# A change to a kernel

A Trainium2 kernel in raw Bass. Each change is traced through the code before it is run; then its result is given, and at the end why.

## The inputs

From the reference program:

~~~python
kernel_name = 'mk_macaron_d2_jaxref_r8_4e11c7'
~~~

The reference program's inputs, by name, type and shape:

~~~text
L0_attn_hidden_states: float32 [1, 1024, 512]
L0_attn_w_qkv: float32 [768, 512]
L0_attn_b_qkv: float32 [768]
L0_attn_w_dense: float32 [512, 512]
L0_attn_b_dense: float32 [512]
L0_ffn_gate_w: float32 [16, 512]
L0_ffn_bias: float32 [16]
L0_ffn_Wg: float32 [16, 256, 512]
L0_ffn_Wu: float32 [16, 256, 512]
L0_ffn_Wd: float32 [16, 512, 256]
L0_ffn_Sg: float32 [256, 512]
L0_ffn_Su: float32 [256, 512]
L0_ffn_Sd: float32 [512, 256]
L1_attn_Wqkv: float32 [512, 384]
L1_attn_bqkv: float32 [384]
L1_attn_Wo: float32 [128, 512]
L1_attn_bo: float32 [512]
L1_ffn_up: float32 [16, 32, 128]
L1_ffn_down: float32 [16, 128, 32]
L1_ffn_perm: int32 [512]
~~~

## The kernel

This version passes the check below. Parts that the changes do not touch are left out, as marked.

~~~python
from contextlib import ExitStack
import concourse.bass as bass
from concourse import mybir
ALU = mybir.AluOpType
ACT = mybir.ActivationFunctionType
AX = mybir.AxisListType
F32 = mybir.dt.float32
F32R = mybir.dt.float32r
BF16 = mybir.dt.bfloat16
I32 = mybir.dt.int32
U32 = mybir.dt.uint32
P = 128
S = 1024
H = 512
T = S // P
KT = H // P
CH = 512
NCH = S // CH
EPS = 1e-5
E = 16
# ... lines 21 to 34 left out
ROUTE_COLS = 2 * T - 1 + TOPK + E
# ... lines 36 to 53 left out
    def load_x(self, sp, rows, more=None):
# ... lines 55 to 112 left out
    def __init__(self, sem, name="norm"):
# ... lines 114 to 122 left out
def transpose_tile(m, pe, nm, bank, t, ready=True):
# ... lines 124 to 145 left out
def some(count):
    return not isinstance(count, int) or count > 0
def moe_layer(m, name):
# ... lines 149 to 151 left out
    with ExitStack() as ctx:
        def sb(what, shape, dt=F32):
            return ctx.enter_context(nc.sbuf_tensor(f"{name}_{what}", shape, dt))
        def sem(what):
            return m.semaphore(f"{name}_{what}")
# ... lines 157 to 174 left out
        with ExitStack() as part:
            def sb(what, shape, dt=F32):
                return part.enter_context(nc.sbuf_tensor(f"{name}_{what}", shape, dt))
            def pb(what, shape, dt=F32):
                return part.enter_context(nc.psum_tensor(f"{name}_{what}", shape, dt))
# ... lines 180 to 188 left out
            consts = sb("consts", [P, ROUTE_COLS])
# ... lines 190 to 196 left out
            mask = sb("mask", [P, T, E], BF16)
# ... lines 198 to 201 left out
            before = sb("before", [P, P], BF16)
# ... lines 203 to 206 left out
            first = sb("first", [P, E])
# ... lines 208 to 512 left out
def routed_blocks(m, name, sem, xn_rows, acc_rows, raw, raw_in, load_raw, down_w,
                  silu, z, zt_hi, zt_lo, token_of, expert_of, raw_at, first_of):
    nc = m.nc
    with ExitStack() as ctx:
        def sb(what, shape, dt=F32):
            return ctx.enter_context(nc.sbuf_tensor(f"{name}_{what}", shape, dt))
        def pb(what, shape, dt=F32):
            return ctx.enter_context(nc.psum_tensor(f"{name}_{what}", shape, dt))
# ... lines 521 to 643 left out
        def _(act):
            def step(b, c):
# ... lines 646 to 671 left out
                if there(b + 2):
# ... lines 673 to 675 left out
                    ks, tokens = halves(s)
# ... lines 677 to 684 left out
        def _(dve):
            def step(b, c):
# ... lines 687 to 703 left out
                if there(b + 2):
                    ks, tokens = halves(s)
# ... lines 706 to 714 left out
def butterfly_layer(m, name, out):
# ... lines 716 to 718 left out
    TC = CH // P
    with ExitStack() as ctx:
        def sb(what, shape, dt=F32):
            return ctx.enter_context(nc.sbuf_tensor(f"{name}_{what}", shape, dt))
        def pb(what, shape, dt=F32):
            return ctx.enter_context(nc.psum_tensor(f"{name}_{what}", shape, dt))
        def sem(what):
            return m.semaphore(f"{name}_{what}")
# ... lines 727 to 754 left out
        def _(sp):
            sp.dma_start(perm_row_i[:, :], m.dram["perm"].rearrange("(a h) -> a h", a=1).broadcast_to([P, H])).then_inc(perm_in, 16)
            sp.dma_start(perm_col_i[:, :], m.dram["perm_col"]).then_inc(perm_in, 16)
            sp.dma_start(index_row[:, :], m.dram["index_row"].rearrange("(a h) -> a h", a=1).broadcast_to([P, H])).then_inc(perm_in, 16)
            sp.dma_start(index_col[:, :], m.dram["index_col"]).then_inc(perm_in, 16)
            sp.dma_start(up[:, :, :], m.dram["up"]).then_inc(w_in, 16)
            sp.dma_start(down[:, :, :], m.dram["down"]).then_inc(w_in, 16)
# ... lines 762 to 778 left out
        def _(pe):
# ... lines 780 to 789 left out
            def outputs(n):
# ... lines 791 to 793 left out
                pe.wait_ge(d_lo_done, (t // TC + 1) * KT)
# ... lines 795 to 833 left out
        def _(act):
            for t in range(T):
                hi_tile(m, act, nm, dn[t % 2], t)
            for u in range(UNITS + 1):
# ... lines 838 to 843 left out
                if u >= 1:
                    c, j = divmod(u - 1, KT)
                    act.wait_ge(dn_done, u)
                    nc.scalar.copy(d_hi[:, j, c * CH:(c + 1) * CH], dn[(u - 1) % 2][:, :]).then_inc(d_hi_done, 1)
        @block.vector
        def _(dve):
            def read(n):
# ... lines 851 to 854 left out
                else:
                    t = n - UNITS
                    nc.vector.scalar_tensor_tensor(out=m.x[:, t, :], in0=io[n % 2][:, :], scalar=0.5, in1=m.x[:, t, :],
                                                   op0=ALU.mult, op1=ALU.add).then_inc(io_read, 1)
# ... lines 859 to 868 left out
            for u in range(UNITS + 1):
# ... lines 870 to 872 left out
                if u >= 1:
                    c, j = divmod(u - 1, KT)
                    dve.wait_ge(d_hi_done, u)
                    nc.vector.tensor_tensor(d_lo[:, j, c * CH:(c + 1) * CH], dn[(u - 1) % 2][:, :],
                                            d_hi[:, j, c * CH:(c + 1) * CH].bitcast(F32), ALU.subtract).then_inc(d_lo_done, 1)
            for n in range(UNITS + TC, UNITS + T):
                read(n)
def full_attention_layer(m, name):
# ... lines 881 to 883 left out
    with ExitStack() as ctx:
        def sb(what, shape, dt=F32):
            return ctx.enter_context(nc.sbuf_tensor(f"{name}_{what}", shape, dt))
        def pb(what, shape, dt=F32):
            return ctx.enter_context(nc.psum_tensor(f"{name}_{what}", shape, dt))
        def sem(what):
            return m.semaphore(f"{name}_{what}")
# ... lines 891 to 903 left out
        top = sb("top", [P, T])
# ... lines 905 to 907 left out
        prob = [sb(f"prob{s}", [P, S]) for s in range(2)]
# ... lines 909 to 912 left out
        sc = [pb(f"sc{s}", [P, S]) for s in range(2)]
# ... lines 914 to 920 left out
        sc_done, top_done, bias_done, prob_done = sem("sc_done"), sem("top_done"), sem("bias_done"), sem("prob_done")
        pt_done, pt_hi_done, pt_lo_done = sem("pt_done"), sem("pt_hi_done"), sem("pt_lo_done")
        inv_done = sem("inv_done")
        TC = CH // P
# ... lines 925 to 927 left out
        def _(sp):
            sp.dma_start(w_raw[:, :, :], m.dram["w1_qkv"]).then_inc(w_in, 16)
            sp.dma_start(wo_raw[:, :], m.dram["w1_out"]).then_inc(w_in, 16)
            sp.dma_start(b_qkv[:, :], m.dram["b1_qkv"]).then_inc(b_in, 16)
            sp.dma_start(b_out[:, :], m.dram["b1_out"].rearrange("(a h) -> a h", a=1).broadcast_to([P, H])).then_inc(b_in, 16)
            m.clear_stale(sp)
        @block.gpsimd
        def _(pool):
            rstd_gpsimd(m, pool, nm)
            pool.wait_ge(w_half, 2)
            nc.gpsimd.tensor_tensor(w_lo[:, :, :], w_raw[:, :, :], w_hi[:, :, :].bitcast(F32), ALU.subtract).then_inc(w_ready, 1)
            nc.gpsimd.tensor_tensor(wo_lo[:, :], wo_raw[:, :], wo_hi[:, :].bitcast(F32), ALU.subtract).then_inc(w_ready, 1)
# ... lines 940 to 944 left out
        def _(pe):
# ... lines 946 to 956 left out
            def scores(t):
# ... lines 958 to 964 left out
                last.then_inc(sc_done, 1)
# ... lines 966 to 973 left out
            def attend(c):
                pe.wait_ge(pt_lo_done, NCH * TC * (c + 1))
# ... lines 976 to 1001 left out
        def _(act):
            for t in range(T):
                hi_tile(m, act, nm, sc[t % 2][:, 0:CH], t)
                if t == 1:
                    act.wait_ge(w_in, 32)
                    nc.scalar.copy(w_hi[:, :, :], w_raw[:, :, :]).then_inc(w_half, 1)
                if t == 2:
                    nc.scalar.copy(wo_hi[:, :], wo_raw[:, :]).then_inc(w_half, 1)
# ... lines 1010 to 1024 left out
            def upper(t):
                for c in range(NCH):
                    act.wait_ge(pt_done, NCH * t + c + 1)
                    nc.scalar.copy(pt_hi[:, c * TC:(c + 1) * TC, t * P:(t + 1) * P],
                                   pt[:, c * CH:(c + 1) * CH].rearrange("p (k c) -> p k c", k=TC)).then_inc(pt_hi_done, 1)
            act.wait_ge(vt_done, 1)
            nc.scalar.copy(v_hi[:, :], pt[:, :]).then_inc(v_hi_done, 1)
# ... lines 1032 to 1036 left out
            for c in range(NCH):
                act.wait_ge(pj_done, PROJ + c + 1)
                nc.scalar.copy(o_hi[:, c * CH:(c + 1) * CH], pj[c][:, :]).then_inc(o_hi_done, 1)
        @block.vector
        def _(dve):
            normalise_vector(m, dve, nm, lambda t: lo_tile(m, dve, nm, sc[t % 2][:, 0:CH], t))
            for u in range(2 * NCH):
# ... lines 1044 to 1046 left out
                nc.vector.scalar_tensor_tensor(out=qk_lo[a][:, cols], in0=pj[u % 2][:, :], scalar=b_qkv[:, a:a + 1],
                                               in1=qk_hi[a][:, cols].bitcast(F32), op0=ALU.add, op1=ALU.subtract).then_inc(qk_read, 1)
            def maximum(t):
                dve.wait_ge(sc_done, t + 1)
                nc.vector.tensor_reduce(top[:, t:t + 1], sc[t % 2][:, :], AX.X, ALU.max).then_inc(top_done, 1)
                dve.wait_ge(top_done, t + 1)
                nc.vector.tensor_scalar(bias[:, t:t + 1], top[:, t:t + 1], -SCALE, None, ALU.mult).then_inc(bias_done, 1)
            def lower(t):
                cols = slice(t * P, (t + 1) * P)
                for c in range(NCH):
                    dve.wait_ge(pt_hi_done, NCH * t + c + 1)
                    keys = slice(c * TC, (c + 1) * TC)
                    nc.vector.tensor_tensor(pt_lo[:, keys, cols], pt[:, c * CH:(c + 1) * CH].rearrange("p (k c) -> p k c", k=TC),
                                            pt_hi[:, keys, cols].bitcast(F32), ALU.subtract).then_inc(pt_lo_done, 1)
            maximum(0)
            dve.wait_ge(v_hi_done, 1)
            nc.vector.tensor_tensor(v_lo[:, :], pt[:, :], v_hi[:, :].bitcast(F32), ALU.subtract).then_inc(v_lo_done, 1)
# ... lines 1064 to 1069 left out
            for c in range(NCH):
                dve.wait_ge(o_hi_done, c + 1)
                cols = slice(c * CH, (c + 1) * CH)
                nc.vector.tensor_tensor(o_lo[:, cols], pj[c][:, :], o_hi[:, cols].bitcast(F32), ALU.subtract).then_inc(o_read, 1)
            dve.wait_ge(inv_done, 1)
            dve.wait_ge(x_biased, 1)
            for t in range(T):
                dve.wait_ge(pj_done, PROJ + NCH + t + 1)
                nc.vector.scalar_tensor_tensor(out=m.x[:, t, :], in0=pj[t % 2][:, :], scalar=inv_total[:, t:t + 1],
                                               in1=m.x[:, t, :], op0=ALU.mult, op1=ALU.add).then_inc(x_done, 1)
                next_stats(m, dve, x_done, t + 1, t)
def causal_attention_layer(m, name):
    nc = m.nc
    HD, KV, QPK = 16, 8, 4
# ... lines 1084 to 1086 left out
    Q_PART = (0, 0, 1, 0, 1, 2)
    K_PART = (0, 1, 0, 2, 1, 0)
    STACK = len(Q_PART) * HD
    MROWS = 3
    with ExitStack() as outer:
        def sem(what):
            return m.semaphore(f"{name}_{what}")
        parts_dram = nc.dram_tensor(f"{name}_parts", [3, QK_ROWS, S], BF16, kind="Internal").ap()
        v_all = outer.enter_context(nc.sbuf_tensor(f"{name}_v_all", [P, T, KV, 2 * HD], F32))
        ks = outer.enter_context(nc.sbuf_tensor(f"{name}_ks", [P, KV * S], BF16))
        with ExitStack() as ctx:
            def sb(what, shape, dt=F32):
                return ctx.enter_context(nc.sbuf_tensor(f"{name}_{what}", shape, dt))
            def pb(what, shape, dt=F32):
                return ctx.enter_context(nc.psum_tensor(f"{name}_{what}", shape, dt))
# ... lines 1102 to 1134 left out
            with nc.Block() as block:
                @block.sync
                def _(sp):
                    sp.dma_start(w_raw[:, :, :], m.dram["w_qkv"]).then_inc(w_in, 16)
                    sp.dma_start(swap_raw[:, :], m.dram["swap"]).then_inc(w_in, 16)
                    sp.dma_start(b_qkv[:, :], m.dram["b_qkv"]).then_inc(c_in, 16)
                    sp.dma_start(cos[:, :], m.dram["cos"]).then_inc(c_in, 16)
                    sp.dma_start(sin[:, :], m.dram["sin"]).then_inc(c_in, 16)
# ... lines 1143 to 1153 left out
                def _(pool):
                    rstd_gpsimd(m, pool, nm)
                    nc.gpsimd.memset(v_all[:, :, :, :], 0.0).then_inc(v_init, 1)
                    for k in range(KT):
                        pool.wait_ge(w_half, k + 1)
                        nc.gpsimd.tensor_tensor(w_lo[:, k, :], w_raw[:, k, :], w_hi[:, k, :].bitcast(F32),
                                                ALU.subtract).then_inc(w_ready, 1)
                    pool.wait_ge(v_init, 1)
                    nc.gpsimd.memset(v_all[:, :, :, HD:HD + 1], 1.0).then_inc(v_init, 1)
                    pool.wait_ge(v_init, 2)
                    nc.gpsimd.memset(ks[STACK:STACK + MROWS, :], 1.0).then_inc(v_init, 1)
                    pool.wait_ge(v_init, 3)
                    for n in range(UNITS + 3):
# ... lines 1167 to 1173 left out
                        if n - 2 in number:
# ... lines 1175 to 1178 left out
                            nc.gpsimd.tensor_tensor(rest[r % 2][:, :], turned[r % 2][:, :], part[r % NPB][:, 0, :],
                                                    ALU.subtract).then_inc(rest_done, 1)
                @block.tensor
                def _(pe):
# ... lines 1183 to 1187 left out
                    for n in range(UNITS + 1):
# ... lines 1189 to 1206 left out
                        elif n == V_UNITS[1]:
                            pe.wait_ge(v_read, NCH)
                            for t in range(T):
                                last = nc.tensor.transpose(xp[t * P // CH][:, t * P % CH:t * P % CH + P],
                                                           vt[:, t * P:(t + 1) * P], m.ident[:, :])
                            last.then_inc(vt_done, 1)
                @block.scalar
                def _(act):
                    for t in range(T):
                        hi_tile(m, act, nm, xp[t % 2], t)
                        if 1 <= t <= KT:
                            if t == 1:
                                act.wait_ge(w_in, 32)
                            nc.scalar.copy(w_hi[:, t - 1, :], w_raw[:, t - 1, :]).then_inc(w_half, 1)
                    nc.scalar.copy(swap[:, :], swap_raw[:, :]).then_inc(w_half, 1)
                    act.wait_ge(c_in, 48)
                    for n in range(UNITS + 4):
# ... lines 1224 to 1235 left out
                        if n - 2 in number:
# ... lines 1237 to 1240 left out
                            nc.scalar.copy(part[r % NPB][:, 0, :], turned[r % 2][:, :]).then_inc(p1_done, 1)
                        if n - 3 in number:
                            r = number[n - 3]
                            act.wait_ge(rest_done, r + 1)
                            nc.scalar.copy(part[r % NPB][:, 1, :], rest[r % 2][:, :]).then_inc(p2_done, 1)
                @block.vector
                def _(dve):
                    normalise_vector(m, dve, nm, lambda t: lo_tile(m, dve, nm, xp[t % 2], t))
                    dve.wait_ge(c_in, 48)
                    for n in range(UNITS + 4):
                        j, c = divmod(n, NCH)
                        cols = slice(c * CH, (c + 1) * CH)
                        if n in number:
                            r = number[n]
                            dve.wait_ge(hi_done, r + 1)
                            nc.vector.scalar_tensor_tensor(out=q_lo[r % 2][:, :], in0=pj[n % 2][:, :], scalar=b_qkv[:, j:j + 1],
                                                           in1=q_hi[r % 2][:, :].bitcast(F32), op0=ALU.add,
                                                           op1=ALU.subtract).then_inc(lo_done, 1)
                            if r >= 2:
                                dve.wait_ge(turned_done, r - 1)
                            nc.vector.scalar_tensor_tensor(out=with_cos[r % 2][:, :], in0=pj[n % 2][:, :],
                                                           scalar=b_qkv[:, j:j + 1], in1=cos[:, cols], op0=ALU.add,
                                                           op1=ALU.mult).then_inc(cos_done, 1)
                        if n - 1 in number:
# ... lines 1265 to 1267 left out
                            nc.vector.tensor_tensor(with_sin[r % 2][:, :], rot[r % 2][:, :], sin[:, c * CH:(c + 1) * CH],
                                                    ALU.mult).then_inc(sin_done, 1)
                        if n - 3 in number:
                            r = number[n - 3]
                            dve.wait_ge(p2_done, r + 1)
                            nc.vector.tensor_tensor(part[r % NPB][:, 2, :], rest[r % 2][:, :], part[r % NPB][:, 1, :],
                                                    ALU.subtract).then_inc(p3_done, 1)
                        if n == V_UNITS[1] + 1:
                            dve.wait_ge(vt_done, 1)
                            dve.wait_ge(v_init, 2)
                            for c in range(NCH):
                                nc.vector.tensor_copy(v_all[:, c * (CH // P):(c + 1) * (CH // P), :, 0:HD],
                                                      xp[c][:, :].rearrange("p (t g d) -> p t g d", t=CH // P, g=KV)).then_inc(v_done, 1)
        with ExitStack() as ctx:
            def sb(what, shape, dt=F32):
                return ctx.enter_context(nc.sbuf_tensor(f"{name}_{what}", shape, dt))
            def pb(what, shape, dt=F32):
                return ctx.enter_context(nc.psum_tensor(f"{name}_{what}", shape, dt))
            BANKS = 3
            QG = QPK * S
# ... lines 1288 to 1296 stand in the diff
            best = sb("best", [P, TC, QPK])
            neg = sb("neg", [P, TC, QPK])
            left = sb("left", [P, TC, QPK])
            neg_parts = [sb(f"neg_parts{h}", [P, TC, MROWS, QPK], BF16) for h in range(NCH)]
            neg_turned = [sb(f"neg_turned{h}", [MROWS * QPK, CH], BF16) for h in range(NCH)]
            prob = [sb(f"prob{s}", [P, QPK, CH]) for s in range(2)]
            out_t = sb("out_t", [P, CH])
            inv = sb("inv", [P, TC, QPK])
            sc = [pb(f"sc{s}", [P, CH]) for s in range(BANKS)]
            mx = [pb(f"mx{s}", [P, CH]) for s in range(BANKS)]
            po = pb("po", [P, CH])
            small = pb("small", [P, 2 * CH], BF16)
            small_f = small[:, :].bitcast(F32)
            c_in2, consts, stack_in, first_q_in = sem("c_in2"), sem("consts"), sem("stack_in"), sem("first_q_in")
            mx_done, mx_read, neg_chain, neg_done, neg_turn, neg_read = (
# ... lines 1312 to 1317 stand in the diff
            HALF0 = sum(t < TC for t, _, _ in MAX_UNITS)
            STEPS = [(0, kb) for kb in range(TC)] + [(1, half * TC + kb) for kb in range(TC) for half in range(2)]
# ... lines 1320 to 1326 stand in the diff
                def _(sp):
                    def load(g):
                        for a in range(len(Q_PART)):
                            rows = slice(a * HD, (a + 1) * HD)
                            sp.dma_start(ks[rows, bass.ds(g * S, S)],
                                         parts_dram[K_PART[a], bass.ds(g * HD, HD), :]).then_inc(stack_in, 16)
                            sp.dma_start(qs[rows, bass.ds(g * QG, QG)].rearrange("d (h s) -> d h s", h=QPK),
                                         parts_dram[Q_PART[a], bass.ds(g * (QPK * HD) + KV * HD, QPK * HD), :].rearrange(
                                             "(h d) s -> d h s", h=QPK)).then_inc(stack_in, 16)
                    for a in range(len(Q_PART)):
                        sp.dma_start(ks[a * HD:(a + 1) * HD, 0:S], parts_dram[K_PART[a], 0:HD, :]).then_inc(stack_in, 16)
                    with sp.Fori(1, KV) as g:
                        sp.wait_ge(stack_in, g * (16 * LOADS) - 16 * LOADS // 2)
# ... lines 1340 to 1365 stand in the diff
                        t, kc, h = MAX_UNITS[i]
                        mu = gn * NMU + i
                        if i == 0:
                            pe.wait_ge(stack_in, gn * (16 * LOADS) + 16 * LOADS // 2)
                            if isinstance(gn, int):
                                pe.wait_ge(first_q_in, 16 * LOADS // 2)
                        if some(mu - (BANKS - 1)):
                            pe.wait_ge(mx_read, mu - (BANKS - 1))
                        w = min(CH, (t + 1) * P - kc * CH)
                        diagonal = t * P < (kc + 1) * CH
                        at = gn * QG + (h * S + t * P)
                        last = nc.tensor.matmul(mx[i % BANKS][:, 0:w], qs[0:STACK, bass.ds(at, P)],
                                                ks[0:STACK, bass.ds(gn * S + kc * CH, w)], start=True, stop=not diagonal)
                        if diagonal:
                            last = nc.tensor.matmul(mx[i % BANKS][:, w - P:w], ident[:, :], mask_qk[:, :], start=False, stop=True)
                        last.then_inc(mx_done, 1)
                    def turn_maxima(gn, h):
                        pe.wait_ge(neg_done, gn * NCH + h + 1)
                        if not isinstance(gn, int) or gn * NCH + h >= 1:
                            pe.wait_ge(neg_read, gn * NCH + h)
                        for u in range(TC):
                            last = nc.tensor.transpose(small[0:MROWS * QPK, u * P:(u + 1) * P],
                                                       neg_parts[h][:, u, :, :].rearrange("p a h -> p (a h)"), ident[:, :])
                        last.then_inc(neg_turn, 1)
                    def scores(g, u, h):
# ... lines 1391 to 1407 stand in the diff
                            pe.wait_ge(po_read, g * NCH + (c + 1))
                        o = max(0, kb * P - c * CH)
                        for h in range(QPK):
                            last = nc.tensor.matmul(po[2 * HD * h:2 * HD * (h + 1), o:CH], v_now[:, kb, :],
                                                    prob[u % 2][:, h, o:CH], start=(kb == 0), stop=(kb == (c + 1) * TC - 1))
                        last.then_inc(pv_done, 1)
                    def turn_output(g, c):
                        pe.wait_ge(po_read, g * NCH + (c + 2))
                        for u in range(TC):
                            last = nc.tensor.transpose(small_f[:, u * P:(u + 1) * P], out_t[:, u * P:(u + 1) * P], m.ident[:, :])
                        last.then_inc(out_turn, 1)
                    def group(g, first, more):
                        for u in range(NS):
                            if u == 0 or u == C0:
                                pe.wait_ge(neg_in[STEPS[u][0]], g * (16 * MROWS) + 16 * MROWS)
                            for h in range(QPK):
                                scores(g, u, h)
                                if more:
                                    maximum(g + 1, UPS * u + h)
                                if h == 2 and u >= 1:
# ... lines 1428 to 1437 stand in the diff
                                pe.wait_ge(ctx_done, g * NCH + 1)
                                turn_maxima(g + 1, 0)
# ... lines 1440 to 1449 stand in the diff
                            turn_maxima(0, 0)
                    turn_maxima(0, 1)
                    group(0, True, True)
                    with pe.Fori(1, KV - 1) as g:
                        group(g, False, True)
                    group(KV - 1, False, False)
                    values(KV - 1, NS - 1)
                    pe.wait_ge(ctx_done, KV * NCH)
                    turn_output(KV - 1, 1)
                @block.scalar
                def _(act):
                    def read_maxima(gn, h):
                        act.wait_ge(neg_turn, gn * NCH + h + 1)
# ... lines 1463 to 1468 stand in the diff
                            o = max(0, kb * P - c * CH)
                            if some(g * NS + u):
                                act.wait_ge(pv_done, g * NS + u)
                            for h in range(QPK):
# ... lines 1473 to 1483 stand in the diff
                                          "(h d) s -> d h s", h=QPK)).then_inc(first_q_in, 16)
                    nc.scalar.activation(warm[:, :], m.ident[0:1, 0:1], ACT.Exp).then_inc(exp_done, BANKS)
                    for h in range(NCH):
                        read_maxima(0, h)
                    group(0, True, True)
# ... lines 1489 to 1531 stand in the diff
                        nc.vector.reciprocal(inv[:, :, :], o[:, :, :, HD]).then_inc(inv_done, 1)
                        dve.wait_ge(inv_done, g * NCH + c + 1)
                        nc.vector.tensor_tensor(m.xn[:, c * TC:(c + 1) * TC, bass.ds(g * (QPK * HD), QPK * HD)].rearrange(
                            "p t (h d) -> p t h d", h=QPK), o[:, :, :, 0:HD],
                            inv[:, :, :].unsqueeze(3).broadcast_to([P, TC, QPK, HD]), ALU.mult).then_inc(ctx_done, 1)
# ... lines 1537 to 1574 stand in the diff
                return ctx.enter_context(nc.sbuf_tensor(f"{name}_{what}", shape, dt))
            def pb(what, shape, dt=F32):
                return ctx.enter_context(nc.psum_tensor(f"{name}_{what}", shape, dt))
            wd_raw = sb("wd_raw", [P, KT, H])
            wd_hi = sb("wd_hi", [P, KT, H], F32R)
            wd_lo = sb("wd_lo", [P, KT, H], F32R)
            b_out = sb("b_out", [P, H])
            xp = [pb(f"xpd{s}", [P, CH]) for s in range(2)]
            yp = [pb(f"yp{s}", [P, CH]) for s in range(2)]
            cm = NormSems(sem, "ctx")
            wd_in, wd_half, wd_ready, x_biased, y_done, x_done = (
                sem("wd_in"), sem("wd_half"), sem("wd_ready"), sem("x_biased"), sem("y_done"), sem("x_done"))
            with nc.Block() as block:
                @block.sync
                def _(sp):
                    sp.dma_start(wd_raw[:, :, :], m.dram["w_dense"]).then_inc(wd_in, 16)
                    sp.dma_start(b_out[:, :], m.dram["b_dense"].rearrange("(a h) -> a h", a=1).broadcast_to([P, H])).then_inc(wd_in, 16)
                @block.gpsimd
                def _(pool):
                    pool.wait_ge(wd_half, 1)
                    nc.gpsimd.tensor_tensor(wd_lo[:, :, :], wd_raw[:, :, :], wd_hi[:, :, :].bitcast(F32),
                                            ALU.subtract).then_inc(wd_ready, 1)
# ... lines 1597 to 1611 left out
                def _(act):
# ... lines 1613 to 1615 left out
                    nc.scalar.copy(wd_hi[:, :, :], wd_raw[:, :, :]).then_inc(wd_half, 1)
# ... lines 1617 to 1627 left out
def program(nc, m_in, out, stages):
# ... lines 1629 to 1634 left out
    m.dram = m_in
    layers = {"moe": moe_layer, "causal": causal_attention_layer, "full": full_attention_layer}
    with ExitStack() as ctx:
        def sb(what, shape, dt=F32):
            return ctx.enter_context(nc.sbuf_tensor(what, shape, dt))
# ... lines 1640 to 1643 left out
        m.ident = sb("ident", [P, P])
# ... lines 1645 to 1654 left out
        with nc.Block() as block:
# ... lines 1656 to 1660 left out
            def _(sp):
                sp.dma_start(m.ident[:, :], m.dram["identity"]).then_inc(ident_in, 16)
                m.load_x(sp, m.dram["hidden"])
                sp.wait_ge(ident_in, 16)
        m.have_stats = False
        for n, stage in enumerate(stages):
# ... lines 1667 to 1673 left out
def layout(inputs):
    import numpy as np
    f = np.ascontiguousarray
    i = {k: np.asarray(v) for k, v in inputs.items()}
# ... lines 1678 to 1681 left out
    gate = np.concatenate([i["L0_ffn_Sg"][None], i["L0_ffn_Wg"]])
    up = np.concatenate([i["L0_ffn_Su"][None], i["L0_ffn_Wu"]])
    down = np.concatenate([i["L0_ffn_Sd"][None], i["L0_ffn_Wd"]])
    gu = np.concatenate([gate, up], axis=1).transpose(0, 2, 1)
    d["w_gu"] = f(gu.reshape(NE, KT, P, 2 * FI).transpose(0, 2, 1, 3).reshape(NE, P, GU_COLS))
    d["w_down"] = f(down.transpose(0, 2, 1).reshape(NE, IT, P, H).transpose(0, 2, 1, 3).reshape(NE, P, IT * H))
    router = np.zeros((H, P), np.float32)
# ... lines 1689 to 1694 left out
    w = np.concatenate([w[:, qpk].reshape(-1, H), w[:, :qpk].reshape(-1, H), w[:, qpk + 1].reshape(-1, H)])
    b = np.concatenate([b[:, qpk].reshape(-1), b[:, :qpk].reshape(-1), b[:, qpk + 1].reshape(-1)])
# ... lines 1697 to 1706 left out
    d["b1_qkv"] = f(i["L1_attn_bqkv"].reshape(-1, P).T)
    d["b1_out"] = f(i["L1_attn_bo"])
    d["identity"] = np.eye(P, dtype=np.float32)
    lower = (np.arange(E)[None, :] < np.arange(E)[:, None]).astype(np.float32)
    d["tie"] = f(np.broadcast_to(lower.reshape(1, -1), (P, E * E)))
    raw_at = np.arange(E) % RAW * W_COLS
    d["route"] = np.concatenate([P * np.arange(1, T), P * np.arange(T) - S, np.arange(TOPK),
                                 np.diff(raw_at, prepend=0)]).astype(np.float32)
    d["index_row"] = np.arange(H, dtype=np.float32)
    d["index_col"] = f(np.arange(H, dtype=np.float32).reshape(KT, P).T)
    inv_freq = np.float32(1) / np.power(np.float32(1e6), np.arange(0, hd, 2, dtype=np.float32) / np.float32(hd))
    angle = inv_freq.astype(np.float32)[:, None] * np.arange(S, dtype=np.float32)[None, :]
    d["cos"] = f(np.tile(np.cos(angle), (2 * P // hd, 1)).astype(np.float32))
    d["sin"] = f(np.tile(np.sin(angle), (2 * P // hd, 1)).astype(np.float32))
    swap = np.zeros((P, P), np.float32)
    for o in range(P):
        if o % hd < hd // 2:
            swap[o + hd // 2, o] = -1
        else:
# ... lines 1726 to 1732 stand in the diff
    import concourse.bacc as _bacc
    from concourse import mybir as _mybir
    from concourse.bass_utils import run_bass_kernel_spmd as _run
    nc = _bacc.Bacc("TRN2", target_bir_lowering=False, num_devices=1)
    arrays, aps = {}, {}
    for name, a in layout(inputs).items():
        arrays[f"in_{name}"] = a
        aps[name] = nc.dram_tensor(f"in_{name}", a.shape, _mybir.dt.from_np(a.dtype), kind="ExternalInput").ap()
    out = nc.dram_tensor("out", (S, H), _mybir.dt.from_np(_np.dtype("float32")), kind="ExternalOutput").ap()
    program(nc, aps, out, STAGES)
    r = _run(nc, [arrays], core_ids=[0])
    return r.results[0]["out"].reshape(1, S, H)
~~~

## The check

Each version is built for the chip and then run in the instruction-level simulator with its race detector on. The run must end, and the outputs must be finite and agree with the reference within bounds. A version can fail by a data race, a semaphore race, a deadlock, NaN or inf, wrong values, a read of memory that it has not written, or a refusal by the build. The simulator fills memory that was never written with NaN and refuses most reads of bytes that still belong to an earlier tile. The race detector takes semaphore waits and drains, with what follows from them, as order. Queue order serves between TensorE's matmuls and transposes, except in the row-tile case below; on another engine it does not order a compute instruction's write after an earlier compute instruction's read, whatever the distance. It also counts as data races, when nothing orders them, two engines on one PSUM bank and 32-partition quadrant, reads included; two matmuls from different row tiles of one tiling mode into one bank and quadrant; and two Pool instructions in which different Q7 cores both read or both write the same 16 partitions, the cores being counted from each operand's start partition. A wait on an engine's compute instruction covers its earlier compute instructions. Most reads of SBUF or PSUM bytes last written under another tensor's name are refused, padding included.

## Change 1, to the kernel above

~~~diff
--- before.py
+++ after.py
@@ -1288,9 +1288,8 @@
             TC = CH // P
             qs = sb("qs", [P, HEADS * S], BF16)
             v_now = sb("v_now", [P, T, 2 * HD])
-            masks = sb("masks", [P, 2, P])
+            later = sb("later", [P, P])
             mask_qk = sb("mask_qk", [P, P], BF16)
-            mask_kq = sb("mask_kq", [P, P], BF16)
             ident = sb("ident", [P, P], BF16)
             warm = sb("warm", [1, 1])
             top = sb("top", [P, NCH, T, QPK])
@@ -1312,6 +1311,7 @@
                 sem("mx_done"), sem("mx_read"), sem("neg_chain"), sem("neg_done"), sem("neg_turn"), sem("neg_read"))
             neg_in = [m.gpsimd_dma_semaphore(f"neg_in{h}", KV * MROWS * 16)[0] for h in range(NCH)]
             sc_done, exp_done, v_ready, pv_done = sem("sc_done"), sem("exp_done"), sem("v_ready"), sem("pv_done")
+            masked, best_done = sem("masked"), sem("best_done")
             po_read, out_turn, inv_done, ctx_done = sem("po_read"), sem("out_turn"), sem("inv_done"), sem("ctx_done")
             MAX_UNITS = [(t, kc, h) for t in range(T) for h in range(QPK) for kc in range(t * P // CH + 1)]
             NMU = len(MAX_UNITS)
@@ -1320,7 +1320,8 @@
             NS = len(STEPS)
             UPS = NMU // NS
             C0 = TC
-            NEG_OPS = (4, 5)
+            NEG_OPS = (4, 4)
+            DIAGONAL = [u for u, (c, kb) in enumerate(STEPS) if kb >= c * TC]
             LOADS = 2 * len(Q_PART)
             with nc.Block() as block:
                 @block.sync
@@ -1340,26 +1341,66 @@
                         load(g)
                 @block.gpsimd
                 def _(pool):
+                    def split_maxima(gn, h):
+                        base = gn * sum(NEG_OPS) + sum(NEG_OPS[:h])
+                        k = 0
+                        if h:
+                            pool.wait_ge(best_done, gn + 1)
+                            source = best[:, :, :]
+                        else:
+                            pool.wait_ge(mx_read, gn * NMU + HALF0)
+                            source = top[:, 0, 0:TC, :]
+                        nc.gpsimd.tensor_scalar(neg[:, :, :], source, -1.0, None, ALU.mult).then_inc(neg_chain, 1)
+                        k += 1
+                        pool.wait_ge(neg_chain, base + k)
+                        if some(gn * NCH + h - 1):
+                            pool.wait_ge(neg_turn, gn * NCH + h - 1)
+                        nc.gpsimd.tensor_copy(neg_parts[h][:, :, 0, :], neg[:, :, :]).then_inc(neg_chain, 1)
+                        k += 1
+                        pool.wait_ge(neg_chain, base + k)
+                        nc.gpsimd.tensor_tensor(left[:, :, :], neg[:, :, :], neg_parts[h][:, :, 0, :], ALU.subtract).then_inc(neg_chain, 1)
+                        k += 1
+                        pool.wait_ge(neg_chain, base + k)
+                        nc.gpsimd.tensor_copy(neg_parts[h][:, :, 1, :], left[:, :, :]).then_inc(neg_chain, 1)
+                        k += 1
+                        pool.wait_ge(neg_chain, base + k)
+                        nc.gpsimd.tensor_tensor(neg_parts[h][:, :, 2, :], left[:, :, :], neg_parts[h][:, :, 1, :],
+                                                ALU.subtract).then_inc(neg_done, 1)
                     def put_maxima(gn, h):
                         pool.wait_ge(neg_read, gn * NCH + h + 1)
                         for a in range(MROWS):
-                            pool.dma_start(qs[STACK + a:STACK + a + 1, bass.ds(gn * QG, QG)].rearrange(
+                            pool.dma_start(qs[STACK + a:STACK + a + 1, gn * QG:(gn + 1) * QG].rearrange(
                                 "a (h s) -> a h s", h=QPK)[:, :, h * CH:(h + 1) * CH],
                                 neg_turned[h][a * QPK:(a + 1) * QPK, :]).then_inc(neg_in[h], 16)
                     def values(g):
                         pool.wait_ge(pv_done, g * NS + 1)
-                        nc.gpsimd.tensor_copy(v_now[:, :, :], v_all[:, :, bass.ds(g, 1), :].rearrange(
+                        nc.gpsimd.tensor_copy(v_now[:, :, :], v_all[:, :, g:g + 1, :].rearrange(
                             "p t a d -> p t (a d)")).then_inc(v_ready, 1)
-                    for h in range(NCH):
-                        put_maxima(0, h)
-                    values(0)
-                    put_maxima(1, 0)
-                    with pool.Fori(1, KV - 1) as g:
+                    def mask(g, u):
+                        c, kb = STEPS[u]
+                        o = kb * P - c * CH
+                        pool.wait_ge(exp_done, g * (NS * QPK) + ((u + 1) * QPK + BANKS))
+                        nc.gpsimd.affine_select(prob[u % 2][:, :, o:o + P], prob[u % 2][:, :, o:o + P], [[0, QPK], [1, P]],
+                                                ALU.is_ge, 0.0, base=0, channel_multiplier=-1).then_inc(masked, 1)
+                    def group(g, first, more):
+                        if not first:
+                            split_maxima(g, 1)
                         values(g)
-                        put_maxima(g, 1)
-                        put_maxima(g + 1, 0)
-                    values(KV - 1)
-                    put_maxima(KV - 1, 1)
+                        for u in range(NS):
+                            if u in DIAGONAL:
+                                mask(g, u)
+                            if u == 1 and not first:
+                                put_maxima(g, 1)
+                            if u == C0 - 1 and more:
+                                split_maxima(g + 1, 0)
+                            if u == C0 + 2 and more:
+                                put_maxima(g + 1, 0)
+                    split_maxima(0, 0)
+                    put_maxima(0, 0)
+                    split_maxima(0, 1)
+                    put_maxima(0, 1)
+                    for g in range(KV):
+                        group(g, g == 0, g < KV - 1)
                 @block.tensor
                 def _(pe):
                     def maximum(gn, i):
@@ -1391,17 +1432,16 @@
                         c, kb = STEPS[u]
                         pe.wait_ge(exp_done, g * (NS * QPK) + (u * QPK + h + 1))
                         o = max(0, kb * P - c * CH)
-                        diagonal = kb * P >= c * CH
                         b = (u * QPK + h) % BANKS
-                        nc_last = nc.tensor.matmul(sc[b][:, o:CH], ks[0:STACK + MROWS, bass.ds(g * S + kb * P, P)],
-                                                   qs[0:STACK + MROWS, bass.ds(g * QG + (h * S + c * CH + o), CH - o)],
-                                                   start=True, stop=not diagonal)
-                        if diagonal:
-                            nc_last = nc.tensor.matmul(sc[b][:, o:o + P], ident[:, :], mask_kq[:, :], start=False, stop=True)
-                        nc_last.then_inc(sc_done, 1)
+                        nc.tensor.matmul(sc[b][:, o:CH], ks[0:STACK + MROWS, bass.ds(g * S + kb * P, P)],
+                                         qs[0:STACK + MROWS, bass.ds(g * QG + (h * S + c * CH + o), CH - o)],
+                                         start=True, stop=True).then_inc(sc_done, 1)
                     def values(g, u):
                         c, kb = STEPS[u]
-                        pe.wait_ge(exp_done, g * (NS * QPK) + ((u + 1) * QPK + BANKS))
+                        if u in DIAGONAL:
+                            pe.wait_ge(masked, g * len(DIAGONAL) + (DIAGONAL.index(u) + 1))
+                        else:
+                            pe.wait_ge(exp_done, g * (NS * QPK) + ((u + 1) * QPK + BANKS))
                         if u == 0:
                             pe.wait_ge(v_ready, g + 1)
                         if kb == 0:
@@ -1428,10 +1468,10 @@
                                     values(g, u - 1)
                                 elif h == 2 and not first:
                                     values(g - 1, NS - 1)
-                            if u == 0 and not first:
+                            if u == 1 and not first:
                                 pe.wait_ge(ctx_done, g * NCH)
                                 turn_maxima(g, 1)
-                            if u == 1 and not first:
+                            if u == 2 and not first:
                                 pe.wait_ge(neg_read, g * NCH + 2)
                                 turn_output(g - 1, 1)
                             if u == C0 + 1 and more:
@@ -1440,10 +1480,12 @@
                             if u == C0 + 4:
                                 if more:
                                     pe.wait_ge(neg_read, g * NCH + NCH + 1)
+                                else:
+                                    pe.wait_ge(ctx_done, g * NCH + 1)
                                 turn_output(g, 0)
                     pe.sem_inc(pv_done, 1)
                     pe.sem_inc(out_turn, 1)
-                    pe.wait_ge(consts, 3)
+                    pe.wait_ge(consts, 2)
                     for i in range(NMU):
                         maximum(0, i)
                         if i == HALF0 + 1:
@@ -1463,6 +1505,10 @@
                         if not isinstance(gn, int) or gn:
                             act.wait_ge(neg_in[h], gn * (16 * MROWS))
                         nc.scalar.copy(neg_turned[h][:, :], small[0:MROWS * QPK, 0:CH]).then_inc(neg_read, 1)
+                    def read_output(g, c):
+                        act.wait_ge(pv_done, g * NS + ((C0, NS)[c] + 1))
+                        act.wait_ge(out_turn, g * NCH + (c + 1))
+                        nc.scalar.copy(out_t[:, :], po[:, :]).then_inc(po_read, 1)
                     def group(g, first, more):
                         for u in range(NS):
                             c, kb = STEPS[u]
@@ -1473,11 +1519,15 @@
                                 act.wait_ge(sc_done, g * (NS * QPK) + (u * QPK + h + 1))
                                 nc.scalar.activation(prob[u % 2][:, h, o:CH], sc[(u * QPK + h) % BANKS][:, o:CH], ACT.Exp,
                                                      scale=SCALE).then_inc(exp_done, 1)
-                                if u == 1 and h == 0 and not first:
+                                if u == 2 and h == 0 and not first:
                                     read_maxima(g, 1)
+                            if u == 0 and not first:
+                                read_output(g - 1, 1)
+                            if u == C0:
+                                read_output(g, 0)
                             if u == C0 + 2 and more:
                                 read_maxima(g + 1, 0)
-                    act.dma_start(masks[:, :, :], m.dram["masks"]).then_inc(c_in2, 16)
+                    act.dma_start(later[:, :], m.dram["later"]).then_inc(c_in2, 16)
                     for a in range(len(Q_PART)):
                         act.dma_start(qs[a * HD:(a + 1) * HD, 0:QG].rearrange("d (h s) -> d h s", h=QPK),
                                       parts_dram[Q_PART[a], KV * HD:KV * HD + QPK * HD, :].rearrange(
@@ -1489,43 +1539,21 @@
                     with act.Fori(1, KV - 1) as g:
                         group(g, False, True)
                     group(KV - 1, False, False)
+                    read_output(KV - 1, 1)
                 @block.vector
                 def _(dve):
                     def maximum(gn, i):
                         t, kc, h = MAX_UNITS[i]
                         w = min(CH, (t + 1) * P - kc * CH)
+                        if i == 0 and some(gn):
+                            dve.wait_ge(neg_done, gn * NCH - 1)
+                        if i == HALF0 and some(gn):
+                            dve.wait_ge(neg_done, gn * NCH)
                         dve.wait_ge(mx_done, gn * NMU + (i + 1))
                         nc.vector.tensor_reduce(top[:, kc, t, h:h + 1], mx[i % BANKS][:, 0:w], AX.X, ALU.max).then_inc(mx_read, 1)
-                    def split_maxima(gn, h, units):
-                        base = gn * sum(NEG_OPS) + sum(NEG_OPS[:h])
-                        dve.wait_ge(mx_read, gn * NMU + units)
-                        k = 0
-                        source = top[:, 0, 0:TC, :]
-                        if h:
-                            nc.vector.tensor_tensor(best[:, :, :], top[:, 0, TC:T, :], top[:, 1, TC:T, :], ALU.max).then_inc(neg_chain, 1)
-                            k += 1
-                            dve.wait_ge(neg_chain, base + k)
-                            source = best[:, :, :]
-                        nc.vector.tensor_scalar(neg[:, :, :], source, -1.0, None, ALU.mult).then_inc(neg_chain, 1)
-                        k += 1
-                        dve.wait_ge(neg_chain, base + k)
-                        if some(gn * NCH + h - 1):
-                            dve.wait_ge(neg_turn, gn * NCH + h - 1)
-                        nc.vector.tensor_copy(neg_parts[h][:, :, 0, :], neg[:, :, :]).then_inc(neg_chain, 1)
-                        k += 1
-                        dve.wait_ge(neg_chain, base + k)
-                        nc.vector.tensor_tensor(left[:, :, :], neg[:, :, :], neg_parts[h][:, :, 0, :], ALU.subtract).then_inc(neg_chain, 1)
-                        k += 1
-                        dve.wait_ge(neg_chain, base + k)
-                        nc.vector.tensor_copy(neg_parts[h][:, :, 1, :], left[:, :, :]).then_inc(neg_chain, 1)
-                        k += 1
-                        dve.wait_ge(neg_chain, base + k)
-                        nc.vector.tensor_tensor(neg_parts[h][:, :, 2, :], left[:, :, :], neg_parts[h][:, :, 1, :],
-                                                ALU.subtract).then_inc(neg_done, 1)
-                    def read_output(g, c):
-                        dve.wait_ge(pv_done, g * NS + ((C0, NS)[c] + 1))
-                        dve.wait_ge(out_turn, g * NCH + (c + 1))
-                        nc.vector.tensor_copy(out_t[:, :], po[:, :]).then_inc(po_read, 1)
+                    def later_best(gn):
+                        dve.wait_ge(mx_read, gn * NMU + NMU)
+                        nc.vector.tensor_tensor(best[:, :, :], top[:, 0, TC:T, :], top[:, 1, TC:T, :], ALU.max).then_inc(best_done, 1)
                     def normalise(g, c):
                         dve.wait_ge(out_turn, g * NCH + (c + 2))
                         o = small_f.rearrange("p (t h d) -> p t h d", t=TC, h=QPK)
@@ -1537,38 +1565,26 @@
                     def group(g, first, more):
                         for u in range(NS):
                             if more:
-                                for i in range(UPS - 1):
+                                for i in range(UPS):
                                     maximum(g + 1, UPS * u + i)
-                            if u == 0 and not first:
-                                read_output(g - 1, 1)
-                            if u == 2 and not first:
+                            if u == 3 and not first:
                                 normalise(g - 1, 1)
-                            if u == C0:
-                                read_output(g, 0)
-                            if more:
-                                maximum(g + 1, UPS * u + UPS - 1)
-                                if UPS * (u + 1) == HALF0:
-                                    split_maxima(g + 1, 0, HALF0)
                             if u == C0 + 5:
                                 normalise(g, 0)
                         if more:
-                            split_maxima(g + 1, 1, NMU)
+                            later_best(g + 1)
                     dve.sem_inc(po_read, 1)
                     dve.sem_inc(ctx_done, 1)
                     dve.wait_ge(c_in2, 16)
-                    nc.vector.tensor_copy(mask_qk[:, :], masks[:, 0, :]).then_inc(consts, 1)
-                    nc.vector.tensor_copy(mask_kq[:, :], masks[:, 1, :]).then_inc(consts, 1)
+                    nc.vector.tensor_copy(mask_qk[:, :], later[:, :]).then_inc(consts, 1)
                     nc.vector.tensor_copy(ident[:, :], m.ident[:, :]).then_inc(consts, 1)
                     for i in range(NMU):
                         maximum(0, i)
-                        if i + 1 == HALF0:
-                            split_maxima(0, 0, HALF0)
-                    split_maxima(0, 1, NMU)
+                    later_best(0)
                     group(0, True, True)
                     with dve.Fori(1, KV - 1) as g:
                         group(g, False, True)
                     group(KV - 1, False, False)
-                    read_output(KV - 1, 1)
                     normalise(KV - 1, 1)
         with ExitStack() as ctx:
             def sb(what, shape, dt=F32):
@@ -1726,7 +1742,7 @@
             swap[o - hd // 2, o] = 1
     d["swap"] = swap
     later = np.where(np.arange(P)[None, :] > np.arange(P)[:, None], np.float32(-1e30), np.float32(0))
-    d["masks"] = f(np.stack([later, later.T], axis=1).astype(np.float32))
+    d["later"] = f(later)
     return d
 def kernel(**inputs):
     import numpy as _np
~~~

### Trace

**Step 1. Hunks in order.**
- SBUF: `masks` [P,2,P] and `mask_kq` go; `later` [P,P] comes.
- Semaphores `masked` and `best_done` are new.
- `NEG_OPS` becomes (4,4); `DIAGONAL` is new.
- Pool: gains `split_maxima` and `mask`, and its `Fori` becomes eight unrolled groups.
- PE: `scores` loses the mask matmul, `values` waits on `masked`, two `small` users move by one step, and the last group gains a wait. `consts` is awaited at 2.
- ACT: gains `read_output` (`po` to `out_t`); `read_maxima(g, 1)` moves to u == 2.
- DVE: loses `split_maxima` and `read_output`, gains `later_best` and two `neg_done` waits.
- Layout: `masks` becomes `later`.

**Step 2. Numbers.** TC=4, QPK=4, BANKS=3. MAX_UNITS has 16 units for t<4 and 32 for the rest, so NMU=48 and HALF0=16. STEPS has 12 entries: c=0 kb 0..3, then c=1 kb 0,4,1,5,2,6,3,7. UPS=4, C0=4, DIAGONAL=[0,1,2,3,5,7,9,11]. SBUF use shrinks.

**Step 3. The `neg_chain` counts.** Four increments precede the last subtraction, which increments `neg_done`. The base is gn*8+4h, and the waits are base+1..base+4. Group 0: 1..4, then 5..8; group 7 ends at 64. This agrees with (4,4).

**Step 4. Are the Pool operands legal?** All of `top`, `best`, `neg`, `left`, `neg_parts` and `prob` are SBUF, so the Trainium skill's PSUM page, which bars GpSimd from PSUM, is not offended. Every operand starts at partition 0, so each Q7 core keeps its own 16 partitions.

**Step 5. Can Pool overwrite `left` or `neg` under an earlier read?** `neg`'s readers are all followed by `neg_chain` waits. `left` is last read by the operation that increments `neg_done`, and no direct Pool wait follows. A `put_maxima` stands between every two splits: (0,0),put,(0,1),put, then split(g,1), put(g,1) at u=1, split(g+1,0) at u=3, put(g+1,0) at u=6. `pool.wait_ge(neg_read, gn * NCH + h + 1)` follows ACT, which follows `neg_turn`, which follows PE's `neg_done` wait. That orders it. `neg_parts[h]` is rewritten after `neg_turn` reaches gn*2+h-1, which is the preceding transpose of the same h.

**Step 6. `top` and `best` across DVE and Pool.** Pool's split(gn,0) reads `top[:, 0, 0:TC, :]`. The next rewrite starts at i=0 behind `neg_done` ≥ gn*2-1, for gn=1 value 1, the count after split(0,0). The later half is read by `later_best`, which is read by split(gn-1,1), giving `neg_done` gn*2, awaited at i=16. A queued DVE write is therefore ordered after the old `top` read, and the next `best` write after Pool's read. `later_best` itself waits for `mx_read` at gn*48+48, so its inputs have landed. Pool reads `best` only after `best_done` gn+1.

**Step 7. Does `mask` zero the right elements?** `prob` has keys on partitions and queries along the free axis. The pattern `[[0, QPK], [1, P]]` with `channel_multiplier=-1` gives q-k, and `is_ge` keeps q>=k. For u=5, (1,4): o=0, keys 512.., queries 512.., a true diagonal. Step 11: o=384. The exponentials wrote o:CH before, so nothing unwritten is read. Future keys now go through Exp unmasked and are then replaced by 0; an overflow would need a score gap near 88 after scaling, which nothing printed suggests. The maxima still use `mask_qk`, taken from `later`, the same array as the former slot 0.

**Step 8. `prob` ordering.** mask(g,u) waits `exp_done` g*48+(u+1)*4+3, all four heads plus the initial 3. PE waits `masked` g*8+index+1: first 1, last 64. ACT rewrites the slot at u+2 after `pv_done` g*12+u+2, which includes values(g,u). ACT, Pool, PE and ACT again form one chain.

**Step 9. Can two engines' increments of `po_read` be confused?** DVE still does `dve.sem_inc(po_read, 1)`, while ACT now adds the rest. PE's first wait is for 1, before values(0,0). ACT's first increment needs `pv_done` 5, that is values(0,3), after that wait. Only DVE's increment can meet it, and ACT's comes later. The final wait is 17 = 1+16.

**Step 10. `po` and `out_t`.** read_output(g,0) waits `pv_done` g*12+5 and `out_turn` 2g+1. PE's values(g,4) waits `po_read` 2g+2, so PE does not write the bank while ACT reads it. For c=1 it is `pv_done` g*12+13, and the next values(g+1,0) waits 2g+3. `out_t` is rewritten only after the previous transpose.

**Step 11. The `small` bank.** turn_maxima(g,1) at u=1 waits `ctx_done` 2g, up to normalise(g-1,0). turn_output(g-1,1) at u=2 waits `neg_read` 2g+2. turn_maxima(g+1,0) at u=5 waits `ctx_done` 2g+1, up to normalise(g-1,1). turn_output(g,0) at u=8 waits `neg_read` 2g+3. In group 7 no maxima intervene, and the new `else` waits `ctx_done` 15, normalise(6,1). The tail waits 16. ACT and DVE reads of the bank never meet, and the same chain protects `inv`.

**Step 12. Is there a cycle?** Prologue: DVE gives `mx_read` 16, Pool gives `neg_done` 1, PE turns at i=17, ACT reads, Pool puts, then split(0,1) after `best_done` 1. PE's turn_maxima(0,1) needs only that.
Middle group: Pool's split(g,1) needs DVE's end of group g-1. values(g) needs PE's values(g-1,11) at u=0 h=2, which needs mask(g-1,11), already earlier on Pool. PE's values(g,0) at u=1 needs mask(g,0), v_now and ACT's read_output(g-1,1) after u=0. The four exponentials of u=0 come before that and need only scores and `pv_done` g*12, that is values(g-1,10), earlier on PE. PE turns at the end of u=1; ACT reads after exp(2,0); Pool, past mask(g,1), puts; PE's u=4 then has `neg_in[1]`. DVE's normalise at u=3 needs PE's u=2. Pool's split at u=3 needs 16 maxima, all issued by PE's u=3. put(g+1,0) at u=6 needs ACT's u=6 read, which needs PE's u=5 turn and steps 0..6 of the exponentials. Step 6's h=3 score comes after values(g,5), and mask(g,5) precedes the put on Pool. No cycle closes. Last group: no maxima; Pool only masks, after put(7,1).

**Step 13. Leftovers.** `consts` now has two increments, and PE waits 2. `later` is loaded with 16 and awaited. `v_now` is rewritten after `pv_done` g*12+1. How many semaphores `m.semaphore` has to give lies in lines left out.

**Step 14. Weighing.** No fault was found. The riskiest new access is Pool's in-place write of `prob`, closed by `pe.wait_ge(masked, g * len(DIAGONAL) + (DIAGONAL.index(u) + 1))` and the `exp_done` wait before it. The shared `po_read` comes next. The forecast is that the version passes.

Verdict before the run: it passes the check (chance of passing: 84 in 100).

### Result

The version passed the check. It also gave the right result on a Trainium2 chip.

## Why change 1 passed

A near version failed with a data race:

~~~text
PsumBankConflict: PSUM bank conflict (core 0): PE WRITE(causal1_small) and the earlier DVE READ(causal1_small) both use PSUM bank 7, partitions 0-31, and nothing orders them: the earlier instruction is DVE instruction #901 and engine PE is only synchronized with DVE instructions through #899.
Prior Instruction I-7588 : DVE TensorTensor wait:S[causal1_inv_done]>=14 out=[dt.float32@xn_set+2432:[[4096, 128], [512, 4], [1, 64]]] in=[dt.float32@causal1_small_set:[[512, 128], [32, 16], [1, 16]], dt.float32@causal1_inv_set:[[16, 128], [1, 16], [0, 16]]] op=AluOpType.mult  update:S[causal1_ctx_done]++1
[cut]
~~~

From that version to this one:

~~~diff
--- before.py
+++ after.py
@@ -1370,10 +1370,10 @@
                         pool.wait_ge(neg_read, gn * NCH + h + 1)
                         for a in range(MROWS):
-                            pool.dma_start(qs[STACK + a:STACK + a + 1, bass.ds(gn * QG, QG)].rearrange(
+                            pool.dma_start(qs[STACK + a:STACK + a + 1, gn * QG:(gn + 1) * QG].rearrange(
                                 "a (h s) -> a h s", h=QPK)[:, :, h * CH:(h + 1) * CH],
                                 neg_turned[h][a * QPK:(a + 1) * QPK, :]).then_inc(neg_in[h], 16)
                     def values(g):
                         pool.wait_ge(pv_done, g * NS + 1)
-                        nc.gpsimd.tensor_copy(v_now[:, :, :], v_all[:, :, bass.ds(g, 1), :].rearrange(
+                        nc.gpsimd.tensor_copy(v_now[:, :, :], v_all[:, :, g:g + 1, :].rearrange(
                             "p t a d -> p t (a d)")).then_inc(v_ready, 1)
                     def mask(g, u):
@@ -1400,8 +1400,6 @@
                     split_maxima(0, 1)
                     put_maxima(0, 1)
-                    group(0, True, True)
-                    with pool.Fori(1, KV - 1) as g:
-                        group(g, False, True)
-                    group(KV - 1, False, False)
+                    for g in range(KV):
+                        group(g, g == 0, g < KV - 1)
                 @block.tensor
                 def _(pe):
@@ -1483,4 +1481,6 @@
                                 if more:
                                     pe.wait_ge(neg_read, g * NCH + NCH + 1)
+                                else:
+                                    pe.wait_ge(ctx_done, g * NCH + 1)
                                 turn_output(g, 0)
                     pe.sem_inc(pv_done, 1)
~~~

The weak place is the PSUM tile `small` in group 7. PE's `turn_output(7, 0)` at u = 8 overwrites what DVE's `normalise(6, 1)` reads. In earlier groups `turn_maxima(g+1, 0)` at u = 5 waits for `ctx_done` at `g * NCH + 1`; with `more` false it is skipped.

Before change 1, DVE ran `read_output(7, 0)` after `normalise(6, 1)`. The `po_read` wait in `turn_output` therefore covered that read, since a wait on an engine's compute instruction covers its earlier compute instructions. The change moves `read_output` to ACT and leaves DVE only the initial `po_read` increment, so the wait no longer covers `normalise(6, 1)`.

The new `else` branch, `pe.wait_ge(ctx_done, g * NCH + 1)`, restores the order: 7*2+1 = 15, which is the initial 1 plus 14 normalises, ending with `normalise(6, 1)`.

The near version lacks it. Its message names the DVE multiply that waits for `inv_done` at 14 (6*2+1+1, so `normalise(6, 1)`). PE is synchronized with DVE through #899, but the read is #901. The deciding rule is stated by the check and the message: two engines on one PSUM bank and quadrant must be ordered. The Trainium skill's PSUM page reports the collision as a hardware error on trn2. Adding the `else` branch without the unrolling of Pool's loop is not run.

The trace in hindsight. Step 11 decided it. It noted that in group 7 "no maxima intervene" and that the new `else` waits `ctx_done` 15 for normalise(6,1), exactly the near version's missing order. It did not say that moving `read_output` to ACT created the need, and step 14 ranked the `prob` write as riskier.



Step 13 left the semaphore supply to left-out lines; the build's success settles it. Step 7's remark on overflow of unmasked scores was a guess; the passing run settles it for these inputs only.

To carry over. When a PSUM evacuation moves from one engine to another, check each wait on its semaphore for what it also ordered on the old engine, especially in the last loop trip, where conditional waits drop out.
